# A change to a kernel

A Trainium2 kernel in Tile for eight cores. Each change is traced through the code before it is run; then its result is given, and at the end why.

## The inputs

From the reference program:

~~~python
kernel_name = 'mk_prb_d1_jaxref_r8_dca872'
_drawn_inputs = setup_float32
def setup_float32(seed: int=0):
    np.random.seed(seed)
    _w = jnp.asarray
    def _L0_attn_setup():
        import jax, jax.numpy as jnp
        import numpy as np
        EMB = 128
        HEADS = 16
        HEAD_SIZE = EMB // HEADS
        B, T = (2, 256)
        key = jax.random.key(0)
        k1, k2, k3 = jax.random.split(key, 3)
        x = jax.random.normal(k1, (B, T, EMB), dtype=jnp.float32)
        w_qkv = jax.random.normal(k2, (EMB, 3 * EMB), dtype=jnp.float32) * EMB ** (-0.5)
        w_proj = jax.random.normal(k3, (EMB, EMB), dtype=jnp.float32) * EMB ** (-0.5)
        b_proj = jnp.zeros((EMB,), dtype=jnp.float32)
        return {'x': x, 'w_qkv': w_qkv, 'w_proj': w_proj, 'b_proj': b_proj}
    _L0_attn_in = _L0_attn_setup()
    def _L0_ffn_setup():
        import jax, jax.numpy as jnp
        import numpy as np
        HIDDEN = 128
        INTER = 512
        N_EXPERTS = 8
        TOP_K = 2
        INIT_STD = 0.02
        key = jax.random.key(0)
        ks = jax.random.split(key, 6)
        x = jax.random.normal(ks[0], (2, 128, HIDDEN), dtype=jnp.float32)
        Wg = jax.random.normal(ks[1], (N_EXPERTS, HIDDEN), dtype=jnp.float32) * INIT_STD
        W1 = jax.random.normal(ks[2], (N_EXPERTS, HIDDEN, INTER), dtype=jnp.float32) * INIT_STD
        b1 = jnp.zeros((N_EXPERTS, INTER), dtype=jnp.float32)
        W2 = jax.random.normal(ks[3], (N_EXPERTS, INTER, HIDDEN), dtype=jnp.float32) * INIT_STD
        b2 = jnp.zeros((N_EXPERTS, HIDDEN), dtype=jnp.float32)
        return {'x': x, 'Wg': Wg, 'W1': W1, 'b1': b1, 'W2': W2, 'b2': b2}
    _L0_ffn_in = _L0_ffn_setup()
    _d = {'L0_attn_x': _L0_attn_in['x'], 'L0_attn_w_qkv': _L0_attn_in['w_qkv'], 'L0_attn_w_proj': _L0_attn_in['w_proj'], 'L0_attn_b_proj': _L0_attn_in['b_proj'], 'L0_ffn_Wg': _L0_ffn_in['Wg'], 'L0_ffn_W1': _L0_ffn_in['W1'], 'L0_ffn_b1': _L0_ffn_in['b1'], 'L0_ffn_W2': _L0_ffn_in['W2'], 'L0_ffn_b2': _L0_ffn_in['b2']}
    _x0 = _d['L0_attn_x']
    _d['L0_attn_x'] = jax.random.normal(jax.random.fold_in(jax.random.key(0), 1), (4, 1024, 128), dtype=_x0.dtype)
    del _x0
    return _d
def setup_float32(seed=0):
    import zlib
    import numpy as np
    out = dict(_drawn_inputs(seed))
    spreads = {'L0_attn_b_proj': (0.0, 0.1), 'L0_ffn_b1': (0.0, 0.483), 'L0_ffn_b2': (0.0, 0.1)}
    factors = {}
    for name, (base, spread) in spreads.items():
        noise = np.random.default_rng([zlib.crc32(name.encode()), seed]).standard_normal(out[name].shape)
        drawn = base * np.exp(spread * noise) if base else spread * noise
        out[name] = jnp.asarray(drawn.astype(out[name].dtype))
    for name, factor in factors.items():
        out[name] = (out[name] * factor).astype(out[name].dtype)
    return out
def setup_inputs():
    return {k: jnp.asarray(v).astype(jnp.bfloat16) for k, v in setup_float32(0).items()}
~~~

## The kernel

This version passes the check below.

~~~python
import concourse.bass as bass
import concourse.tile as tile
from concourse import mybir
from concourse.masks import make_identity
BF = mybir.dt.bfloat16
F32 = mybir.dt.float32
ACTF = mybir.ActivationFunctionType
ALU = mybir.AluOpType
ET = mybir.EngineType
PSUM = bass.MemoryType.PSUM
SCALE = 8 ** -0.5
def input_shard_spec():
    return {"L0_attn_x": (("core_a", "core_b"), None, None)}
def kernel(tc, ins, outs):
    nc = tc.nc
    x = ins["L0_attn_x"]
    wqkv, wproj, bproj = ins["L0_attn_w_qkv"], ins["L0_attn_w_proj"], ins["L0_attn_b_proj"]
    Wg, W1, b1, W2, b2 = (ins["L0_ffn_" + k] for k in ("Wg", "W1", "b1", "W2", "b2"))
    out = outs[0]
    par_sp = nc.sync.partition_id() % 2
    par_v = nc.vector.partition_id() % 2
    import contextlib
    with contextlib.ExitStack() as st:
        cst = st.enter_context(tc.tile_pool(name="cst", bufs=1))
        wk = st.enter_context(tc.tile_pool(name="wk", bufs=1))
        pp = st.enter_context(tc.tile_pool(name="pp", bufs=4))
        sm = st.enter_context(tc.tile_pool(name="sm", bufs=2))
        psS = st.enter_context(tc.tile_pool(name="psS", bufs=2, space=PSUM))
        psA = st.enter_context(tc.tile_pool(name="psA", bufs=2, space=PSUM))
        xin = cst.tile([128, 8, 128], BF, name="xin")
        xv = x[0].rearrange("(j p) c -> p j c", p=128)
        nc.sync.dma_start(out=xin[:, 0:4, :], in_=xv[:, 0:4, :])
        nc.scalar.dma_start(out=xin[:, 4:8, :], in_=xv[:, 4:8, :])
        wq = cst.tile([128, 384], BF, name="wq")
        nc.sync.dma_start(out=wq[:], in_=wqkv[:, :])
        wg = cst.tile([8, 128], BF, name="wg")
        nc.scalar.dma_start(out=wg[:], in_=Wg[:, :])
        wp = cst.tile([128, 128], BF, name="wp")
        nc.scalar.dma_start(out=wp[:], in_=wproj[:, :])
        b2p = cst.tile([9, 128], BF, name="b2p")
        nc.sync.dma_start(out=b2p[0:8, :], in_=b2[:, :])
        nc.sync.dma_start(out=b2p[8:9, :], in_=bproj[:].unsqueeze(0))
        b1t = cst.tile([128, 8, 4], BF, name="b1t")
        nc.sync.dma_start(out=b1t[:], in_=b1.rearrange("e (p k) -> p e k", k=4), allow_slow_non_contiguous=True)
        xo = cst.tile([128, 4, 128], BF, name="xo")
        xov = x[0].rearrange("(c p two) d -> two p c d", p=128, two=2)
        nc.sync.dma_start(out=xo[:], in_=xov[bass.ds(par_sp, 1), :, :, :].squeeze(0))
        w1 = cst.tile([128, 8, 512], BF, name="w1")
        w2 = cst.tile([128, 8, 4, 128], BF, name="w2")
        for g in range(2):
            nc.sync.dma_start(out=w1[:, 4 * g:4 * g + 4, :], in_=W1[4 * g:4 * g + 4].rearrange("e h i -> h e i"))
            nc.sync.dma_start(out=w2[:, 4 * g:4 * g + 4], in_=W2[4 * g:4 * g + 4].rearrange("e (p k) h -> p e k h", k=4))
        ident = cst.tile([128, 128], BF, name="ident")
        make_identity(nc, ident[:])
        vz = cst.tile([128, 8, 16, 32], BF, name="vz")
        nc.gpsimd.memset(vz[:].bitcast(F32), 0.0)
        oz = cst.tile([128, 4, 4, 8], BF, name="oz")
        nc.gpsimd.memset(oz[:], 0.0)
        for j in range(4):
            nc.gpsimd.memset(oz[:, j, j, :], 1.0)
        km = cst.tile([128, 4], F32, name="km")
        kmi = cst.tile([128, 4, 4], F32, name="kmi")
        nc.gpsimd.memset(kmi[:], 1.0)
        nc.gpsimd.affine_select(out=kmi[:], in_=kmi[:], pattern=[[-8, 4], [-32, 4]], compare_op=ALU.is_ge, fill=0.0, base=0, channel_multiplier=1)
        nc.gpsimd.affine_select(out=kmi[:], in_=kmi[:], pattern=[[8, 4], [32, 4]], compare_op=ALU.is_ge, fill=0.0, base=7, channel_multiplier=-1)
        nc.vector.tensor_reduce(out=km[:], in_=kmi[:], axis=mybir.AxisListType.X, op=ALU.add)
        iot = cst.tile([128, 130], F32, name="iot")
        nc.gpsimd.iota(iot[:], pattern=[[1, 130]], base=0, channel_multiplier=-1, allow_small_or_imprecise_dtypes=True)
        msk = cst.tile([128, 64], BF, name="msk")
        nc.vector.tensor_scalar(out=msk[:], in0=iot[:].rearrange("p (q two) -> p two q", two=2)[:, bass.ds(par_v, 1), 0:64].squeeze(1),
                                scalar1=0.0, scalar2=None, op0=ALU.is_ge)
        ioe = cst.tile([128, 8], F32, name="ioe")
        nc.gpsimd.iota(ioe[:], pattern=[[1, 8]], base=0, channel_multiplier=0, allow_small_or_imprecise_dtypes=True)
        mhalf = cst.tile([128, 8], F32, name="mhalf")
        nc.gpsimd.memset(mhalf[:], -0.5)
        tA = cst.tile([128, 512], F32, name="tA")
        tB = cst.tile([128, 512], F32, name="tB")
        tC = cst.tile([128, 512], BF, name="tC")
        tD = cst.tile([128, 512], BF, name="tD")
        nc.gpsimd.memset(tA[:], 1.4)
        nc.gpsimd.memset(tB[:], 0.5)
        nc.gpsimd.memset(tD[:], 0.5)
        nc.gpsimd.tensor_tensor(out=tC[:], in0=tA[:], in1=tB[:], op=ALU.pow)
        nc.gpsimd.tensor_tensor(out=tC[:], in0=tA[:,0:1].to_broadcast([128,512]), in1=tD[:], op=ALU.pow)
        nc.gpsimd.tensor_tensor(out=tC[:], in0=tC[:], in1=tD[:], op=ALU.mult)
        nc.gpsimd.tensor_tensor(out=tC[:,0:256], in0=tC[:,0:256], in1=tD[:,0:256], op=ALU.mult)
        nc.gpsimd.tensor_scalar(out=tC[:], in0=tD[:], scalar1=tA[:,0:1], scalar2=tA[:,1:2], op0=ALU.is_equal, op1=ALU.mult)
        nc.gpsimd.tensor_scalar(out=tC[:], in0=tD[:], scalar1=tA[:,0:1], scalar2=tA[:,1:2], op0=ALU.add, op1=ALU.mult)
        nc.gpsimd.tensor_copy(out=tC[:], in_=tD[:])
        nc.vector.tensor_tensor(out=tC[:], in0=tC[:], in1=tD[:], op=ALU.mult)
        nc.vector.tensor_scalar(out=tC[:], in0=tD[:], scalar1=tA[:,0:1], scalar2=tA[:,1:2], op0=ALU.is_equal, op1=ALU.mult)
        nc.vector.tensor_scalar(out=tC[:], in0=tD[:], scalar1=tA[:,0:1], scalar2=None, op0=ALU.is_equal)
        nc.vector.tensor_scalar(out=tC[:], in0=tD[:], scalar1=1.0, scalar2=2.0, op0=ALU.is_equal, op1=ALU.mult)
        stt = cst.tile([128, 8, 6], F32, name="stt")
        mv = cst.tile([128, 8, 2], F32, name="mv")
        rs = cst.tile([128, 8], F32, name="rs")
        xn = cst.tile([128, 8, 128], BF, name="xn")
        for j in range(8):
            nc.vector.bn_stats(out=stt[:, j, :], in_=xin[:, j, :])
        for j in range(8):
            nc.vector.bn_aggr(out=mv[:, j, :], in_=stt[:, j, :])
        ve = cst.tile([128, 8], F32, name="ve")
        nc.vector.tensor_scalar(out=ve[:], in0=mv[:, :, 1], scalar1=1e-5, scalar2=None, op0=ALU.add)
        nc.gpsimd.tensor_tensor(out=rs[:], in0=ve[:], in1=mhalf[:], op=ALU.pow)
        for j in range(8):
            nc.vector.tensor_scalar(out=xn[:, j, :], in0=xin[:, j, :], scalar1=mv[:, j, 0:1], scalar2=rs[:, j:j + 1],
                                    op0=ALU.subtract, op1=ALU.mult)
        xnT = cst.tile([128, 1024], BF, name="xnT")
        tp = psA.tile([128, 1024], BF, name="tp", tag="acc")
        for j in range(8):
            nc.tensor.transpose(tp[:, 128 * j:128 * (j + 1)], xn[:, j, :], ident[:])
        nc.vector.tensor_copy(out=xnT[:, 0:512], in_=tp[:, 0:512])
        nc.scalar.copy(out=xnT[:, 512:1024], in_=tp[:, 512:1024])
        xq = cst.tile([128, 512], BF, name="xq")
        nc.vector.tensor_copy(out=xq[:], in_=xnT[:].rearrange("c (n two) -> c two n", two=2)[:, bass.ds(par_v, 1), :].squeeze(1))
        wgT = cst.tile([128, 8], BF, name="wgT")
        tg = psA.tile([128, 8], BF, name="tg", tag="acc")
        nc.tensor.transpose(tg[:], wg[:], ident[0:8, 0:8])
        nc.vector.tensor_copy(out=wgT[:], in_=tg[:])
        qT = cst.tile([128, 512], BF, name="qT")
        kT = cst.tile([128, 1024], BF, name="kT")
        kz = cst.tile([128, 4, 1024], BF, name="kz")
        pk = psS.tile([128, 3, 512], F32, name="pk", tag="S")
        for h in range(2):
            nc.tensor.matmul(pk[:, h, :], lhsT=wq[:, 128:256], rhs=xnT[:, 512 * h:512 * (h + 1)], start=True, stop=True)
        nc.tensor.matmul(pk[:, 2, :], lhsT=wq[:, 0:128], rhs=xq[:], start=True, stop=True)
        nc.vector.tensor_copy(out=kT[:, 0:512], in_=pk[:, 0, :])
        nc.scalar.copy(out=kT[:, 512:1024], in_=pk[:, 1, :])
        nc.scalar.copy(out=qT[:], in_=pk[:, 2, :])
        for j in range(4):
            nc.vector.tensor_scalar(out=kz[:, j, :], in0=kT[:], scalar1=km[:, j:j + 1], scalar2=None, op0=ALU.mult)
        pv = psS.tile([128, 3, 512], F32, name="pv", tag="S")
        for kb in range(8):
            nc.tensor.matmul(pv[:, kb // 4, 128 * (kb % 4):128 * (kb % 4 + 1)], lhsT=xnT[:, 128 * kb:128 * (kb + 1)],
                             rhs=wq[:, 256:384], start=True, stop=True)
        vzv = vz[:].rearrange("p k (i j) w -> p k i j w", j=4)
        for j in range(4):
            for hf in range(2):
                nc.vector.tensor_copy(
                    out=vzv[:, 4 * hf:4 * hf + 4, :, j, 8 * j:8 * j + 8].rearrange("p k i d -> p (k i) d"),
                    in_=pv[:, hf, :].rearrange("p (ki j d) -> p ki j d", j=4, d=8)[:, :, j, :])
        pg = psA.tile([128, 4, 8], F32, name="pg", tag="acc")
        for c in range(4):
            nc.tensor.matmul(pg[:, c, :], lhsT=xq[:, 128 * c:128 * (c + 1)], rhs=wgT[:], start=True, stop=True)
        lg = cst.tile([128, 4, 8], F32, name="lg")
        nc.vector.tensor_copy(out=lg[:], in_=pg[:])
        mx = cst.tile([128, 4, 8], F32, name="mx")
        mi = cst.tile([128, 4, 8], mybir.dt.uint32, name="mi")
        for c in range(4):
            nc.vector.max(out=mx[:, c, :], in_=lg[:, c, :])
            nc.vector.max_index(out=mi[:, c, :], in_max=mx[:, c, :], in_values=lg[:, c, :])
        mif = cst.tile([128, 4, 2], F32, name="mif")
        nc.vector.tensor_copy(out=mif[:], in_=mi[:, :, 0:2])
        dl = cst.tile([128, 4], F32, name="dl")
        nc.vector.tensor_tensor(out=dl[:], in0=mx[:, :, 1], in1=mx[:, :, 0], op=ALU.subtract)
        ed = cst.tile([128, 4], F32, name="ed")
        nc.scalar.activation(out=ed[:], in_=dl[:], func=ACTF.Exp)
        wt = cst.tile([128, 4, 2], F32, name="wt")
        e1 = cst.tile([128, 4], F32, name="e1")
        nc.vector.tensor_scalar(out=e1[:], in0=ed[:], scalar1=1.0, scalar2=None, op0=ALU.add)
        nc.vector.reciprocal(out=wt[:, :, 0], in_=e1[:])
        nc.vector.tensor_tensor(out=wt[:, :, 1], in0=wt[:, :, 0], in1=ed[:], op=ALU.mult)
        gt = cst.tile([128, 4, 9], F32, name="gt")
        nc.gpsimd.memset(gt[:], 1.0)
        oh = cst.tile([128, 4, 8], F32, name="oh")
        for c in range(4):
            nc.vector.tensor_scalar(out=oh[:, c, :], in0=ioe[:], scalar1=mif[:, c, 0:1], scalar2=wt[:, c, 0:1], op0=ALU.is_equal, op1=ALU.mult)
            nc.vector.tensor_scalar(out=gt[:, c, 0:8], in0=ioe[:], scalar1=mif[:, c, 1:2], scalar2=wt[:, c, 1:2], op0=ALU.is_equal, op1=ALU.mult)
        nc.vector.tensor_tensor(out=gt[:, :, 0:8], in0=gt[:, :, 0:8], in1=oh[:], op=ALU.add)
        gb = cst.tile([128, 4, 9], BF, name="gb")
        nc.vector.tensor_copy(out=gb[:], in_=gt[:])
        gT = cst.tile([9, 512], BF, name="gT")
        tgt = psA.tile([9, 512], BF, name="tgt", tag="acc")
        for c in range(4):
            nc.tensor.transpose(tgt[:, 128 * c:128 * (c + 1)], gb[:, c, :], ident[:])
        nc.vector.tensor_copy(out=gT[:], in_=tgt[:])
        b1f = cst.tile([128, 8, 4], F32, name="b1f")
        nc.vector.tensor_copy(out=b1f[:], in_=b1t[:])
        ym = cst.tile([128, 4, 128], F32, name="ym")
        nc.vector.tensor_copy(out=ym[:], in_=xo[:])
        yb = cst.tile([128, 4, 128], BF, name="yb")
        def sets_of(c):
            if c == 0:
                banks = [([(4 * i + 2 * u, 0, 2, 0), (4 * i + 2 * u + 1, 0, 2, 192)], 384) for u in range(2) for i in range(4)]
                groups = [banks]
            elif c == 1:
                groups = [[([(4 * i + j, 0, 4, 0)], 448) for j in range(4) for i in range(4)]]
            elif c == 2:
                groups = [[([(4 * i + j, 0, 4, 0)], 512) for j in range(4) for i in range(4)],
                          [([(4 * i + 2 * u, 4, 6, 0), (4 * i + 2 * u + 1, 4, 6, 192)], 384) for u in range(2) for i in range(4)]]
            else:
                groups = [[([(4 * i + j, 0, 4, 0)], 512) for j in range(4) for i in range(4)],
                          [([(4 * i + j, 4, 8, 0)], 448) for j in range(4) for i in range(4)]]
            res = []
            for g in groups:
                for a in range(0, len(g), 3):
                    res.append(g[a:a + 3])
            return res
        def pieces(c, bank):
            r = []
            for (h, k0, k1, col) in bank[0]:
                for kb in range(k0, k1):
                    n = 64 if kb == 2 * c + 1 else 128
                    r.append((h, kb, col, n))
                    col += n
            return r
        def do_S(c, s):
            ps = psS.tile([128, 3, 512], F32, name="ps", tag="S")
            lists = [pieces(c, b) for b in s]
            for k in range(max(map(len, lists))):
                for b, l in enumerate(lists):
                    if k < len(l):
                        h, kb, col, n = l[k]
                        i, j = h // 4, h % 4
                        nc.tensor.matmul(ps[:, b, col:col + n], lhsT=kz[32 * i:32 * i + 32, j, 128 * kb:128 * kb + 128],
                                         rhs=qT[32 * i:32 * i + 32, 128 * c + 128 - n:128 * c + 128], start=True, stop=True)
            return ps
        def do_exp(c, s, ps):
            w = s[0][1]
            pt = pp.tile([128, 3, 512], BF, name="pt", tag="pt")
            nc.scalar.activation(out=pt[:, 0:len(s), 0:w], in_=ps[:, 0:len(s), 0:w], func=ACTF.Exp, scale=SCALE)
            nb = len(s)
            offs = [col for (h, kb, col, n) in pieces(c, s[0]) if kb >= 2 * c]
            for o in offs:
                v = pt[:, 0:nb, o:o + 64]
                nc.vector.tensor_tensor(out=v, in0=v, in1=msk[:].unsqueeze(1).broadcast_to([128, nb, 64]), op=ALU.mult)
            return pt
        started = {}
        def do_PV(c, s, pt, acc, last):
            lists = [pieces(c, b) for b in s]
            for k in range(max(map(len, lists))):
                for b, l in enumerate(lists):
                    if k < len(l):
                        h, kb, col, n = l[k]
                        i, j = h // 4, h % 4
                        for (o, lw) in ((0, vz[:, kb, h, :]), (128, oz[:, j].rearrange("p a d -> p (a d)"))):
                            first = (c, i) not in started
                            started[(c, i)] = 1
                            nc.tensor.matmul(acc[32 * i:32 * i + 32, o + 128 - n:o + 128], lhsT=lw, rhs=pt[:, b, col:col + n],
                                             start=first, stop=False, skip_group_check=True, tile_position=(0, 32 * i))
        def attn_chunks(chunks, after=None):
            todo = [(c, s) for c in chunks for s in sets_of(c)]
            ps_next = do_S(*todo[0])
            acc = None
            for n, (c, s) in enumerate(todo):
                ps = ps_next
                if n == 0 or todo[n - 1][0] != c:
                    acc = psA.tile([128, 512], F32, name="acc", tag="acc")
                pt = do_exp(c, s, ps)
                if n + 1 < len(todo):
                    ps_next = do_S(*todo[n + 1])
                do_PV(c, s, pt, acc, False)
                if n + 1 == len(todo) or todo[n + 1][0] != c:
                    rec = sm.tile([128, 128], F32, name="rec")
                    on = sm.tile([128, 128], BF, name="on")
                    nc.vector.reciprocal(out=rec[:], in_=acc[:, 128:256])
                    nc.vector.tensor_tensor(out=on[:], in0=acc[:, 0:128], in1=rec[:], op=ALU.mult)
                    pj = psA.tile([128, 128], F32, name="pj", tag="acc")
                    nc.tensor.matmul(pj[:], lhsT=gT[:, 128 * c:128 * c + 128], rhs=b2p[:], start=True, stop=False)
                    nc.tensor.matmul(pj[:], lhsT=on[:], rhs=wp[:], start=False, stop=True)
                    nc.vector.tensor_tensor(out=ym[:, c, :], in0=ym[:, c, :], in1=pj[:], op=ALU.add)
        def moe():
            for e in range(8):
                g = pp.tile([128, 4, 512], BF, name="g", tag="g", bufs=2)
                for hf in range(2):
                    ph = psS.tile([128, 3, 512], F32, name="ph", tag="S")
                    for q in range(2):
                        ic = 2 * hf + q
                        nc.tensor.matmul(ph[:, q, :], lhsT=w1[:, e, :].rearrange("h (p k) -> h k p", k=4)[:, ic, :], rhs=xq[:], start=True, stop=True)
                    for q in range(2):
                        ic = 2 * hf + q
                        nc.scalar.activation(out=g[:, ic, :], in_=ph[:, q, :], func=ACTF.Gelu, bias=b1f[:, e, ic:ic + 1])
                po = psA.tile([128, 4, 128], F32, name="po", tag="acc")
                for c in range(4):
                    for ic in range(4):
                        nc.tensor.matmul(po[:, c, :], lhsT=g[:, ic, 128 * c:128 * c + 128], rhs=w2[:, e, ic, :], start=(ic == 0), stop=(ic == 3))
                for c in range(4):
                    nc.vector.scalar_tensor_tensor(out=ym[:, c, :], in0=po[:, c, :], scalar=gt[:, c, e:e + 1], in1=ym[:, c, :], op0=ALU.mult, op1=ALU.add)
        attn_chunks([0, 1, 2])
        moe()
        attn_chunks([3])
        nc.vector.tensor_copy(out=yb[:], in_=ym[:])
        every = cst.tile([128, 8, 4, 128], BF, name="every")
        with tc.collective(replica_groups=[list(range(8))], shared_outs=[every[:]], sems=1) as cc:
            (recv,) = cc.sems
            inc = cc.remote_dma_broadcast_einops(every[:], yb[:], remote_sem=recv, repeat="R p c f -> S p R c f")
            cc.wait_inc(recv, inc, acquire=[every[:]])
        for b in range(4):
            ov = out[b].rearrange("(c p two) d -> two p c d", p=128, two=2)
            for t in range(2):
                nc.sync.dma_start(out=ov[t], in_=every[:, 2 * b + t])
~~~

## The check

Each version is built for the chip and then run in the instruction-level simulator with its race detector on. The run must end, and the outputs must be finite and agree with the reference within bounds. A version can fail by a data race, a semaphore race, a deadlock, NaN or inf, wrong values, a read of memory that it has not written, or a refusal by the build. The simulator fills memory that was never written with NaN and refuses most reads of bytes that still belong to an earlier tile. Tile gives a tile its slot at its first write; tiles of one tag take their slots in the order in which the code first writes them, while other ready work may be reordered; a deadlock over slots is found when the kernel is built. The race detector takes semaphore waits and drains, with what follows from them, as order. Queue order serves between TensorE's matmuls and transposes, except in the row-tile case below; on another engine it does not order a compute instruction's write after an earlier compute instruction's read, whatever the distance. It also counts as data races, when nothing orders them, two engines on one PSUM bank and 32-partition quadrant, reads included; two matmuls from different row tiles of one tiling mode into one bank and quadrant; and two Pool instructions in which different Q7 cores both read or both write the same 16 partitions, the cores being counted from each operand's start partition. A wait on an engine's compute instruction covers its earlier compute instructions. Most reads of SBUF or PSUM bytes last written under another tensor's name are refused, padding included.

## Change 1, to the kernel above

~~~diff
--- before.py
+++ after.py
@@ -80,8 +80,6 @@
         nc.gpsimd.memset(tA[:], 1.4)
         nc.gpsimd.memset(tB[:], 0.5)
         nc.gpsimd.memset(tD[:], 0.5)
-        nc.gpsimd.tensor_tensor(out=tC[:], in0=tA[:], in1=tB[:], op=ALU.pow)
-        nc.gpsimd.tensor_tensor(out=tC[:], in0=tA[:,0:1].to_broadcast([128,512]), in1=tD[:], op=ALU.pow)
         nc.gpsimd.tensor_tensor(out=tC[:], in0=tC[:], in1=tD[:], op=ALU.mult)
         nc.gpsimd.tensor_tensor(out=tC[:,0:256], in0=tC[:,0:256], in1=tD[:,0:256], op=ALU.mult)
         nc.gpsimd.tensor_scalar(out=tC[:], in0=tD[:], scalar1=tA[:,0:1], scalar2=tA[:,1:2], op0=ALU.is_equal, op1=ALU.mult)
@@ -101,7 +99,7 @@
             nc.vector.bn_aggr(out=mv[:, j, :], in_=stt[:, j, :])
         ve = cst.tile([128, 8], F32, name="ve")
         nc.vector.tensor_scalar(out=ve[:], in0=mv[:, :, 1], scalar1=1e-5, scalar2=None, op0=ALU.add)
-        nc.gpsimd.tensor_tensor(out=rs[:], in0=ve[:], in1=mhalf[:], op=ALU.pow)
+        nc.scalar.activation(out=rs[:], in_=ve[:], func=ACTF.Ln); nc.scalar.activation(out=rs[:], in_=rs[:], func=ACTF.Exp, scale=-0.5)
         for j in range(8):
             nc.vector.tensor_scalar(out=xn[:, j, :], in0=xin[:, j, :], scalar1=mv[:, j, 0:1], scalar2=rs[:, j:j + 1],
                                     op0=ALU.subtract, op1=ALU.mult)
~~~

### Trace

1. The diff, hunk by hunk.
- Hunk 1 removes two Pool instructions: `tC = tA pow tB` and `tC = tA[:,0:1].to_broadcast pow tD`. Both wrote all of `tC` ([128, 512] BF, pool `cst`, bufs=1). `tA`, `tB`, `tD` and their memsets stay.
- Hunk 2 replaces the Pool `rs = ve pow mhalf` by two ScalarE activations: `rs = Ln(ve)`, then `rs = Exp(-0.5 * rs)` in place. Buffers: `ve`, `rs`, both [128, 8] F32 in `cst`. `mhalf` keeps its memset and loses its reader.

2. Hunk 1: who writes `tC` before its first remaining read? The lines after `tC = cst.tile([128, 512], BF, name="tC")` are, in order: memset of `tA` to 1.4, of `tB` to 0.5, of `tD` to 0.5. No memset names `tC`. The next line is now `nc.gpsimd.tensor_tensor(out=tC[:], in0=tC[:], in1=tD[:], op=ALU.mult)`. Its `in0` is `tC[:]`, all 512 columns on 128 partitions.

3. Could an earlier line have filled `tC` under that name? Going through the code above it: `xin`, `wq`, `wg`, `wp`, `b2p`, `b1t`, `xo`, `w1`, `w2` are filled by DMA; `ident`, `vz`, `oz`, `km`, `kmi`, `iot`, `msk`, `ioe`, `mhalf` by their own instructions. None writes `tC`. In the version before, the first removed line `out=tC[:], in0=tA[:], in1=tB[:], op=ALU.pow` was the first writer. With both gone, the first access to `tC` is a read by the instruction that also writes it.

4. What does that read meet? Tile gives a tile its slot at its first write, and this instruction is both the first read and the first write of `tC`. Either the builder objects to a read of a tile with no writer, or the slot is given by the output and the read takes bytes never written. `cst` has bufs=1 and a distinct name per tile, so `tC`'s bytes hold no earlier data under that name. The simulator fills such memory with NaN, so 512 BF elements per partition come in as NaN. The product NaN * 0.5 is NaN, written back into `tC`.

5. Does later code hide the fault? The next line multiplies `tC[:,0:256]` by `tD` again, reading the NaN. After that `tensor_scalar(out=tC[:], in0=tD[:], ...)` overwrites all of `tC` from `tD`, and `tensor_copy` sets 0.5. The Vector lines then read defined values. `tC` reaches no output. So the output would not carry the NaN, but the read itself of unwritten memory has happened on every core and on every schedule, since the dependency on the first writer no longer exists to be placed before it.

6. Hunk 2: is `ve` written before `Ln`? `nc.vector.tensor_scalar(out=ve[:], in0=mv[:, :, 1], scalar1=1e-5, ...)` writes all 8 columns. Variance of a row of 128 normal draws is near 1, so Ln is finite and near 0, and Exp of -0.5 times it gives 1/sqrt. The Trainium skill's ScalarE page gives exp errors up to 165 ULP in its measured range, far below BF rounding in `xn`. The values close on that.

7. Hunk 2: order. `Ln` writes `rs`, the next activation reads and writes `rs` in place at the same addresses, and the eight Vector `tensor_scalar` lines read `rs[:, j:j + 1]`. All are tile accesses, and Tile tracks RAW, WAR and WAW and emits the semaphores. Operands are F32 SBUF with immediate scale, legal for ScalarE. Table sets: the ScalarE page says a back-end pass puts a load before each activation that needs one, and that a set with both exp and ln exists. `rs` is first written by `Ln` in full. No fault here.

8. `mhalf` and `tB` are now written and never read. With no reader and no later writer of either, these writes leave no wait behind here. The removed Pool instructions incremented nothing by hand, so no wait count set by hand changes.

9. Weighing. Hunk 2 holds up. Hunk 1 takes away the only writes of `tC` ahead of `in0=tC[:]`, so the warm-up multiply reads a tile never written. This is certain on every schedule and comes early in the Pool stream. NaN in `tC` is a consequence of the same read, and a build objection would name the same cause. The forecast is a failure as a read of memory never written.

Verdict before the run: it reads memory that it has not written, or goes out of bounds (chance of passing: 4 in 100).

### Result

The version read memory that it had not written, or went out of bounds.

~~~text
concourse.bass_interp.WorkerFailure: Worker process crashed during simulation: 1 (exit code 1), 2 (exit code 1), 3 (exit code 1), 4 (exit code 1), 5 (exit code 1), 6 (exit code 1), 8 (exit code 1)
Worker 1 raised RuntimeError: Attempt to read data for sbuf tensor tC_167 (id: 26) accessed memory that's uninitialized
(The other workers' errors are in this exception's `raised`, and on stderr.)
~~~

## Trying a fix

Steps 2 to 4 found this fault: the message's uninitialized sbuf tensor tC_167 is `tC`, read by the Pool multiply with `in0=tC[:]`. A repair must give that first access a written input. Reading `tD[:]`, already set to 0.5, needs no extra instruction.

~~~diff
--- before.py
+++ after.py
@@ -81,5 +81,5 @@
         nc.gpsimd.memset(tB[:], 0.5)
         nc.gpsimd.memset(tD[:], 0.5)
-        nc.gpsimd.tensor_tensor(out=tC[:], in0=tC[:], in1=tD[:], op=ALU.mult)
+        nc.gpsimd.tensor_tensor(out=tC[:], in0=tD[:], in1=tD[:], op=ALU.mult)
         nc.gpsimd.tensor_tensor(out=tC[:,0:256], in0=tC[:,0:256], in1=tD[:,0:256], op=ALU.mult)
         nc.gpsimd.tensor_scalar(out=tC[:], in0=tD[:], scalar1=tA[:,0:1], scalar2=tA[:,1:2], op0=ALU.is_equal, op1=ALU.mult)
~~~

The multiply now reads only `tD` and writes all 512 columns of `tC`, so the next line's read of `tC[:,0:256]` meets 0.25. All operands start at partition 0, and no tile or space is added. The remaining risk is the Ln and Exp pair on `rs`, first reached now: its order is tracked by Tile and its error should be small beside BF rounding. That risk weighs little. Chance of passing: 93 in 100.

The patched version passed the check.

The run confirms that giving the first multiply a written input removes the error and that no second fault shows; the patched version was not run on a chip. It cures the fault, with no added wait or undone hunk. It gives up only `tC` as an input of that warm-up multiply. A memset of `tC` beside that of `tD` would keep it, for one more Pool instruction. The `Ln` and `Exp` pair passed only together with the patch.

## Why change 1 failed

The deciding rule is the check's: a read such as this multiply's, of memory the version has not written, is refused, whether or not the value reaches an output. In the passing kernel the first `ALU.pow` line, with `out=tC[:]`, wrote all 512 columns before the first multiply took them as input, and the second `ALU.pow` line wrote them all again. Either one would have been enough for that read; the change removed both, and no other line before the multiply writes `tC`.

On a chip only stale bytes would be multiplied: a full `tensor_scalar` from `tD` overwrites `tC`, and no output reads it. So the code shows the checker alone objecting; a chip was not run.

The trace in hindsight. Steps 2 to 4 decided it: steps 2 and 3 hold, and so does step 4 up to the read of bytes never written. The result settles the doubt left open in step 4, whether the builder would object or the read would meet unwritten bytes: the simulation raised the error. Step 4's continuation, that NaN is written back and step 5's next line reads it, did not happen, as the run stopped at a refused read; step 9 repeats it where it calls NaN in `tC` a consequence of the read. Step 7 found no fault in the `Ln` and `Exp` pair; the patched version leaves those lines alone and passed.

To carry over. When warm-up or dummy instructions are deleted, check that all the bytes of a scratch tile that a remaining line takes as an input still have a writer before that line, even if the tile never reaches an output.
